# A change to a kernel

A Trainium2 kernel in Tile for eight cores. Each change is traced through the code before it is run; then its result is given, and at the end why.

## The inputs

From the reference program:

~~~python
kernel_name = 'mk_decoder_preln_d1_seqx_r4_574ece'
~~~

The reference program's inputs, by name, type and shape, before any split over the cores:

~~~text
x: bfloat16 [32, 100, 512]
ctx_512: bfloat16 [32, 361, 128]
L0_attn_wq: bfloat16 [512, 16, 128]
L0_attn_wk: bfloat16 [512, 16, 128]
L0_attn_wv: bfloat16 [512, 16, 128]
L0_attn_wo: bfloat16 [16, 128, 512]
L0_attn_q_scale: bfloat16 [128]
L0_attn_k_scale: bfloat16 [128]
L0_xattn_Wq: bfloat16 [512, 512]
L0_xattn_Wkv_expand: bfloat16 [1024, 128]
L0_xattn_Wout: bfloat16 [512, 512]
L0_ffn_Wg: bfloat16 [1408, 512]
L0_ffn_Wu: bfloat16 [1408, 512]
L0_ffn_Wd: bfloat16 [512, 1408]
L0_ffn_Wr: bfloat16 [8, 512]
L0_ffn_Ag: bfloat16 [8, 16, 512]
L0_ffn_Bg: bfloat16 [8, 1408, 16]
L0_ffn_Au: bfloat16 [8, 16, 512]
L0_ffn_Bu: bfloat16 [8, 1408, 16]
L0_ffn_Ad: bfloat16 [8, 16, 1408]
L0_ffn_Bd: bfloat16 [8, 512, 16]
~~~

## The kernel

This version passes the check below.

~~~python
from contextlib import ExitStack
import concourse.bass as bass
import concourse.tile as tile
from concourse import mybir
from concourse.masks import make_identity
BF = mybir.dt.bfloat16
HF = mybir.dt.float16
F32 = mybir.dt.float32
U32 = mybir.dt.uint32
ACT = mybir.ActivationFunctionType
ALU = mybir.AluOpType
AX = mybir.AxisListType
NB = 4
T = 100
TT = NB * T
D = 512
KT = 4
H = 16
DFF = 1408
NI = 11
def input_shard_spec():
    return {
        "x": (("core_a", "core_b", "hbm"), None, None),
        "ctx_512": (("core_a", "core_b", "hbm"), None, None),
    }
def win(b):
    return 128 if b < NB - 1 else T
def kernel(tc, ins, outs):
    nc = tc.nc
    ins = {k: v[tuple([slice(None)] * len(v.shape))] for k, v in ins.items()}
    out = outs[0][:, :, :]
    with ExitStack() as es:
        const = es.enter_context(tc.sbuf_pool(name="const", bufs=1))
        wts = es.enter_context(tc.sbuf_pool(name="wts", bufs=1))
        act = es.enter_context(tc.sbuf_pool(name="act", bufs=1))
        wk = es.enter_context(tc.sbuf_pool(name="wk", bufs=2))
        psum = es.enter_context(tc.psum_pool(name="psum", bufs=1))
        p1c = tc.sbuf_pool(name="p1", bufs=1)
        p1 = p1c.__enter__()
        NBUF = {"mm": 2, "rb": 2, "S": 2, "po": 2}
        def ps(tag, shape, dtype=F32):
            return psum.tile(shape, dtype, tag=tag, name="ps_" + tag, bufs=NBUF[tag])
        x_sb = act.tile([128, NB, D], BF, name="x_sb")
        for b in range(NB):
            nc.sync.dma_start(out=x_sb[:T, b, :], in_=ins["x"][b])
        wq, wk_, wv = [], [], []
        def load_qkv(hg, which):
            for lst, n in which:
                t = p1.tile([128, KT, 512], BF, name="w", tag="w" + n, bufs=3)
                src = ins["L0_attn_w" + n].rearrange("(k p) h d -> p k (h d)", p=128)
                nc.sync.dma_start(out=t[:], in_=src[:, :, hg * 512:(hg + 1) * 512])
                lst.append(t)
        load_qkv(0, ((wq, "q"), (wk_, "k"), (wv, "v")))
        qks = const.tile([128, 2], BF, name="qks")
        nc.scalar.dma_start(out=qks[:, 0:1], in_=ins["L0_attn_q_scale"].unsqueeze(1))
        nc.scalar.dma_start(out=qks[:, 1:2], in_=ins["L0_attn_k_scale"].unsqueeze(1))
        for hg in range(1, 4):
            load_qkv(hg, ((wq, "q"), (wk_, "k"), (wv, "v")))
        wo = wts.tile([128, H, D], BF, name="wo")
        for g in range(4):
            nc.sync.dma_start(out=wo[:, g * 4:g * 4 + 4, :],
                              in_=ins["L0_attn_wo"][g * 4:g * 4 + 4].rearrange("h d e -> d h e"))
        ctxT = act.tile([128, NB, 112], BF, name="ctxT")
        for b in range(NB):
            nc.sync.dma_start_transpose(out=ctxT[:, b:b + 1, :], in_=ins["ctx_512"][b, 0:112, :])
        wkvT = wts.tile([128, 1, 1024], BF, name="wkvT")
        nc.sync.dma_start_transpose(out=wkvT[:], in_=ins["L0_xattn_Wkv_expand"])
        wqT = wts.tile([128, KT, 512], BF, name="wqT")
        nc.sync.dma_start_transpose(out=wqT[:], in_=ins["L0_xattn_Wq"])
        woT = wts.tile([128, KT, 512], BF, name="woT")
        nc.sync.dma_start_transpose(out=woT[:], in_=ins["L0_xattn_Wout"])
        wrn = wk.tile([8, 512], BF, name="wrn", tag="wrn", bufs=1)
        nc.sync.dma_start(out=wrn[:], in_=ins["L0_ffn_Wr"])
        wgT = wts.tile([128, KT, DFF], BF, name="wgT")
        nc.sync.dma_start_transpose(out=wgT[:], in_=ins["L0_ffn_Wg"])
        wuT = wts.tile([128, KT, DFF], BF, name="wuT")
        nc.sync.dma_start_transpose(out=wuT[:], in_=ins["L0_ffn_Wu"])
        aT = {}
        for n in "gu":
            aT[n] = wts.tile([128, KT, 128], BF, name="aT" + n)
            nc.sync.dma_start_transpose(out=aT[n][:], in_=ins["L0_ffn_A" + n].rearrange("e r d -> (e r) d"))
        bT = {}
        for n in "gu":
            natb = wk.tile([128, NI, 8, 16], BF, name="natb", tag="natb", bufs=2)
            for e in range(8):
                nc.sync.dma_start(out=natb[:, :, e, :], in_=ins["L0_ffn_B" + n][e].rearrange("(i p) r -> p i r", p=128))
            bT[n] = wts.tile([128, NI, 128], BF, name="bT" + n)
            nc.sync.dma_start_transpose(out=bT[n][:], in_=natb[:].rearrange("p i e r -> p (i e r)"))
        adT = wts.tile([128, NI, 128], BF, name="adT")
        nc.sync.dma_start_transpose(out=adT[:], in_=ins["L0_ffn_Ad"].rearrange("e r f -> (e r) f"))
        wdT = wts.tile([128, NI, D], BF, name="wdT")
        nc.sync.dma_start_transpose(out=wdT[:], in_=ins["L0_ffn_Wd"])
        natbd = wk.tile([128, 4, 8, 16], BF, name="natbd", tag="natbd", bufs=1)
        for i in range(4):
            nc.sync.dma_start(out=natbd[:, i], in_=ins["L0_ffn_Bd"][:, i * 128:(i + 1) * 128, :].rearrange("e p r -> p e r"))
        bdT = wts.tile([128, 4, 128], BF, name="bdT")
        nc.sync.dma_start_transpose(out=bdT[:], in_=natbd[:].rearrange("p i e r -> p (i e r)"))
        sqk = const.tile([128, 1], F32, name="sqk")
        nc.vector.tensor_tensor(out=sqk[:], in0=qks[:, 0:1], in1=qks[:, 1:2], op=ALU.mult)
        identb = const.tile([128, 128], BF, name="identb")
        make_identity(nc, identb[:])
        identh = const.tile([128, 128], HF, name="identh")
        nc.vector.tensor_copy(out=identh[:], in_=identb[:])
        ones32 = const.tile([128, 32], BF, name="ones32")
        nc.vector.memset(ones32[:], 1.0)
        sel = const.tile([128, 128], HF, name="sel")
        nc.vector.memset(sel[:], 0.0)
        for j in range(4):
            nc.vector.memset(sel[32 * j:32 * j + 1, :], 1.0)
        maskz = const.tile([128, 4, T], F32, name="maskz")
        nc.gpsimd.memset(maskz[:], 0.0)
        maskb = const.tile([128, 4, T], HF, name="maskb")
        nc.gpsimd.affine_select(out=maskb[:], in_=maskz[:], pattern=[[0, 4], [-1, T]], compare_op=ALU.is_ge,
                                fill=-30000.0, base=0, channel_multiplier=1)
        eps6 = const.tile([128, 1], F32, name="eps6")
        nc.vector.memset(eps6[:], 1e-6)
        iota8 = const.tile([128, 8], F32, name="iota8")
        nc.gpsimd.iota(iota8[:], pattern=[[1, 8]], base=0, channel_multiplier=0, allow_small_or_imprecise_dtypes=True)
        mhalf = const.tile([128, 1], F32, name="mhalf")
        nc.vector.memset(mhalf[:], -0.5)
        nc.scalar.preload_act_table_set("natural_log_exp_and_others")
        def layernorm_T(src_b, dstT, b, tag):
            st = wk.tile([128, 6], F32, name="st", tag="st", bufs=4)
            nc.vector.bn_stats(out=st[:T], in_=src_b)
            mv = wk.tile([128, 2], F32, name="mv", tag="mv", bufs=4)
            nc.vector.bn_aggr(out=mv[:T], in_=st[:T])
            vv = wk.tile([128, 1], F32, name="vv", tag="vv", bufs=4)
            nc.vector.tensor_scalar(out=vv[:T], in0=mv[:T, 1:2], scalar1=1e-5, scalar2=None, op0=ALU.add)
            rs = wk.tile([128, 1], F32, name="rs", tag="rs", bufs=4)
            nc.gpsimd.tensor_tensor(out=rs[:T], in0=vv[:T], in1=mhalf[:T], op=ALU.pow)
            xn = wk.tile([128, D], HF, name="xn", tag="xn", bufs=2)
            nc.vector.tensor_scalar(out=xn[:T], in0=src_b, scalar1=mv[:T, 0:1], scalar2=rs[:T], op0=ALU.subtract,
                                    op1=ALU.mult)
            pt = ps(tag, [128, KT, T], HF)
            for k in range(KT):
                nc.tensor.transpose(pt[:, k, :], xn[:T, k * 128:(k + 1) * 128], identh[:T, :T])
            nc.vector.tensor_copy(out=dstT[:, :, b * T:(b + 1) * T], in_=pt[:])
        xnT = p1.tile([128, KT, TT], HF, name="xnT")
        for b in range(NB):
            layernorm_T(x_sb[:T, b, :], xnT, b, "po")
        oT = act.tile([128, H, TT], HF, name="oT")
        RW, HT, VS = {}, {}, {}
        def stage_qk(hg):
            for nm, w in (("q", wq[hg]), ("k", wk_[hg])):
                rw = p1.tile([128, 4, TT], HF, name="rw" + nm, tag="rw" + nm, bufs=2)
                for j in range(4):
                    p = ps("mm", [128, TT])
                    for k in range(KT):
                        nc.tensor.matmul(p[:], lhsT=w[:, k, j * 128:(j + 1) * 128], rhs=xnT[:, k, :], start=(k == 0),
                                         stop=(k == KT - 1))
                    nc.scalar.copy(out=rw[:, j, :], in_=p[:])
                RW[nm, hg] = rw
        def stage_norm(hg):
            for nm in ("q", "k"):
                rw = RW[nm, hg]
                sq = p1.tile([128, 4, TT], BF, name="sq", tag="sq", bufs=1)
                nc.vector.tensor_tensor(out=sq[:], in0=rw[:], in1=rw[:], op=ALU.mult)
                ss = ps("rb", [128, TT])
                for j in range(4):
                    nc.tensor.matmul(ss[32 * j:32 * j + 32, :], lhsT=ones32[:], rhs=sq[:, j, :], start=True, stop=True,
                                     skip_group_check=True)
                ln = p1.tile([128, TT], F32, name="ln", tag="ln", bufs=2)
                nc.scalar.activation(out=ln[:], in_=ss[:], func=ACT.Ln, bias=eps6[:], scale=1.0 / 128)
                rr = p1.tile([128, TT], HF, name="rr", tag="rr", bufs=2)
                nc.scalar.activation(out=rr[:], in_=ln[:], func=ACT.Exp, scale=-0.5)
                ht = p1.tile([128, 4, TT], HF, name="ht" + nm, tag="ht" + nm, bufs=2)
                for j in range(4):
                    R = ps("rb", [128, TT])
                    nc.tensor.matmul(R[:], lhsT=sel[32 * j:32 * j + 32, :], rhs=rr[32 * j:32 * j + 32, :], start=True,
                                     stop=True)
                    if nm == "q":
                        nc.vector.scalar_tensor_tensor(out=ht[:, j, :], in0=rw[:, j, :], scalar=sqk[:], in1=R[:],
                                                       op0=ALU.mult, op1=ALU.mult)
                    else:
                        nc.vector.tensor_tensor(out=ht[:, j, :], in0=rw[:, j, :], in1=R[:], op=ALU.mult)
                HT[nm, hg] = ht
        def stage_v(hg):
            v = p1.tile([128, NB, 512], HF, name="v", tag="v", bufs=2)
            for b in range(NB):
                p = ps("mm", [128, 512])
                for k in range(KT):
                    nc.tensor.matmul(p[:win(b)], lhsT=xnT[:, k, b * T:b * T + win(b)], rhs=wv[hg][:, k, :],
                                     start=(k == 0), stop=(k == KT - 1))
                nc.any.tensor_copy(out=v[:T, b, :], in_=p[:T])
            VS[hg] = v
        def stage_attn(hg, b):
            q, k, v = HT["q", hg], HT["k", hg], VS[hg]
            S = ps("S", [128, 4, T])
            for j in range(4):
                nc.tensor.matmul(S[:win(b), j, :], lhsT=q[:, j, b * T:b * T + win(b)], rhs=k[:, j, b * T:(b + 1) * T],
                                 start=True, stop=True)
            nm_ = wk.tile([128, 4], F32, name="nmx", tag="nmx", bufs=4)
            nc.vector.tensor_reduce(out=nm_[:T], in_=S[:T], axis=AX.X, op=ALU.max, negate=True)
            den = wk.tile([128, 4], F32, name="den", tag="den", bufs=4)
            P = wk.tile([128, 4, T], HF, name="P", tag="P", bufs=4)
            for j in range(4):
                nc.scalar.activation(out=P[:T, j, :], in_=S[:T, j, :], func=ACT.Exp, bias=nm_[:T, j:j + 1],
                                     accum_out=den[:T, j:j + 1])
            rden = wk.tile([128, 4], F32, name="rden", tag="rden", bufs=4)
            nc.vector.reciprocal(out=rden[:T], in_=den[:T])
            Pn = wk.tile([128, 4, T], HF, name="Pn", tag="Pn", bufs=4)
            nc.gpsimd.tensor_tensor(out=Pn[:T], in0=P[:T], in1=rden[:T].unsqueeze(2).to_broadcast([T, 4, T]), op=ALU.mult)
            pt = ps("po", [128, 4, T], HF)
            for j in range(4):
                nc.tensor.transpose(pt[:T, j, :], Pn[:T, j, :], identh[:T, :T])
            PT = wk.tile([128, 4, T], HF, name="PT", tag="PT", bufs=4)
            nc.vector.tensor_copy(out=PT[:T], in_=pt[:T])
            O = ps("po", [128, 4, T])
            for j in range(4):
                nc.tensor.matmul(O[:, j, :], lhsT=v[:T, b, j * 128:(j + 1) * 128], rhs=PT[:T, j, :], start=True,
                                 stop=True)
            nc.any.tensor_copy(out=oT[:, hg * 4:hg * 4 + 4, b * T:(b + 1) * T], in_=O[:])
        stage_qk(0)
        stage_norm(0)
        stage_v(0)
        for hg in range(1, 4):
            stage_qk(hg)
            for b in range(NB):
                stage_attn(hg - 1, b)
            stage_norm(hg)
            stage_v(hg)
        for b in range(NB):
            stage_attn(3, b)
        p1c.__exit__(None, None, None)
        late = es.enter_context(tc.sbuf_pool(name="late", bufs=1, reuse_waits="tile"))
        wrT = wts.tile([128, KT, 8], BF, name="wrT")
        pt = ps("po", [128, KT, 8], BF)
        for k in range(KT):
            nc.tensor.transpose(pt[:, k, :], wrn[:, k * 128:(k + 1) * 128], identb[:8, :8])
        nc.vector.tensor_copy(out=wrT[:], in_=pt[:])
        k2z = late.tile([128, 4, NB, 4, T], HF, name="k2z")
        nc.gpsimd.memset(k2z[:], 0.0)
        for m in range(4):
            p = ps("mm", [128, NB, T])
            nc.tensor.matmul(p[:], lhsT=wkvT[:, 0, m * 128:(m + 1) * 128], rhs=ctxT[:, :, 0:T], start=True, stop=True)
            for j in range(4):
                nc.any.tensor_copy(out=k2z[32 * j:32 * j + 32, m, :, j, :], in_=p[32 * j:32 * j + 32])
        v2 = late.tile([128, NB, H, 33], HF, name="v2")
        nc.vector.memset(v2[:, :, :, 32:33], 1.0)
        for b in range(NB):
            p = ps("mm", [128, 512])
            nc.tensor.matmul(p[:112], lhsT=ctxT[:, b, :], rhs=wkvT[:, 0, 512:1024], start=True, stop=True)
            nc.any.tensor_copy(out=v2[:T, b, :, 0:32], in_=p[:T].rearrange("p (h d) -> p h d", h=H))
        x1 = late.tile([128, NB, D], F32, name="x1")
        xn2T = late.tile([128, KT, TT], HF, name="xn2T")
        xn3T = late.tile([128, KT, TT], HF, name="xn3T")
        q2 = late.tile([128, 4, TT], HF, name="q2")
        masks = late.tile([128, 4, NB, 8], BF, name="masks")
        maskT = late.tile([128, 4, TT], BF, name="maskT")
        last_exp = [None]
        def stage_wo(b):
            p = ps("mm", [128, D])
            for h in range(H):
                nc.tensor.matmul(p[:win(b)], lhsT=oT[:, h, b * T:b * T + win(b)], rhs=wo[:, h, :], start=(h == 0),
                                 stop=(h == H - 1))
            nc.vector.tensor_tensor(out=x1[:T, b, :], in0=p[:T], in1=x_sb[:T, b, :], op=ALU.add)
            layernorm_T(x1[:T, b, :], xn2T, b, "rb")
        def stage_q2(h):
            c = slice(h * 200, h * 200 + 200)
            for m in range(4):
                p = ps("mm", [128, 200])
                for k in range(KT):
                    nc.tensor.matmul(p[:], lhsT=wqT[:, k, m * 128:(m + 1) * 128], rhs=xn2T[:, k, c], start=(k == 0),
                                     stop=(k == KT - 1))
                nc.scalar.mul(out=q2[:, m, c], in_=p[:], mul=float(32.0 ** -0.5))
        def stage_xattn(b):
            w = 128 if b % 2 == 0 else T
            at2 = wk.tile([128, H, 32], HF, name="at2", tag="at2")
            for mh in range(2):
                O2 = ps("rb", [128, 8, 33])
                for m in (2 * mh, 2 * mh + 1):
                    S = ps("S", [128, 4, T])
                    Sf = S[:w].rearrange("p a t -> p (a t)")
                    nc.tensor.matmul(Sf, lhsT=q2[:, m, b * T:b * T + w],
                                     rhs=k2z[:, m, b, :, :].rearrange("p a t -> p (a t)"), start=True, stop=False)
                    nc.tensor.matmul(Sf, lhsT=identh[:, 0:w], rhs=maskb[:].rearrange("p a t -> p (a t)"), start=False,
                                     stop=True)
                    nm_ = wk.tile([128, 4], F32, name="nmx", tag="nmx", bufs=4)
                    nc.vector.tensor_reduce(out=nm_[:T], in_=S[:T], axis=AX.X, op=ALU.max, negate=True)
                    P = wk.tile([128, 4, T], HF, name="P", tag="P", bufs=4)
                    for j in range(4):
                        nc.scalar.activation(out=P[:T, j, :], in_=S[:T, j, :], func=ACT.Exp, bias=nm_[:T, j:j + 1])
                    pt = ps("po", [128, 4, T], HF)
                    for j in range(4):
                        nc.tensor.transpose(pt[:T, j, :], P[:T, j, :], identh[:T, :T])
                    PT = wk.tile([128, 4, T], HF, name="PT", tag="PT", bufs=4)
                    nc.vector.tensor_copy(out=PT[:T], in_=pt[:T])
                    for j in range(4):
                        h = m * 4 + j
                        nc.tensor.matmul(O2[:T, h - 8 * mh, :], lhsT=PT[:T, j, :], rhs=v2[:T, b, h, :], start=True,
                                         stop=True)
                rden = wk.tile([128, 8, 1], F32, name="rden2", tag="rden2")
                nc.vector.reciprocal(out=rden[:T], in_=O2[:T, :, 32:33])
                nc.vector.tensor_tensor(out=at2[:T, 8 * mh:8 * mh + 8, :], in0=O2[:T, :, 0:32],
                                        in1=rden[:T].to_broadcast([T, 8, 32]), op=ALU.mult)
            pt = ps("po", [128, KT, T], HF)
            at2f = at2[:].rearrange("p h d -> p (h d)")
            for k in range(KT):
                nc.tensor.transpose(pt[:, k, :], at2f[:T, k * 128:(k + 1) * 128], identh[:T, :T])
            at2T = wk.tile([128, KT, T], HF, name="at2T", tag="at2T")
            nc.vector.tensor_copy(out=at2T[:], in_=pt[:])
            p = ps("mm", [128, D])
            for k in range(KT):
                nc.tensor.matmul(p[:T], lhsT=at2T[:, k, :], rhs=woT[:, k, :], start=(k == 0), stop=(k == KT - 1))
            nc.vector.tensor_tensor(out=x1[:T, b, :], in0=p[:T], in1=x1[:T, b, :], op=ALU.add)
            layernorm_T(x1[:T, b, :], xn3T, b, "po")
        def stage_router(b):
            p = ps("mm", [128, 8])
            for k in range(KT):
                nc.tensor.matmul(p[:T], lhsT=xn3T[:, k, b * T:b * T + T], rhs=wrT[:, k, :], start=(k == 0),
                                 stop=(k == KT - 1))
            mx = wk.tile([128, 1], F32, name="rmx", tag="rmx")
            nc.vector.tensor_reduce(out=mx[:T], in_=p[:T], axis=AX.X, op=ALU.max, negate=True)
            pr = wk.tile([128, 8], F32, name="pr", tag="pr")
            sm = wk.tile([128, 1], F32, name="sm", tag="sm")
            last_exp[0] = nc.scalar.activation(out=pr[:T], in_=p[:T], func=ACT.Exp, bias=mx[:T], accum_out=sm[:T])
            rsm = wk.tile([128, 1], F32, name="rsm", tag="rsm")
            nc.vector.reciprocal(out=rsm[:T], in_=sm[:T])
            nc.vector.tensor_scalar(out=pr[:T], in0=pr[:T], scalar1=rsm[:T], scalar2=None, op0=ALU.mult)
            m8 = wk.tile([128, 8], F32, name="m8", tag="m8")
            nc.vector.max(out=m8[:T], in_=pr[:T])
            ix = wk.tile([128, 8], U32, name="ix", tag="ix")
            nc.vector.max_index(out=ix[:T], in_max=m8[:T], in_values=pr[:T])
            ixf = wk.tile([128, 2], F32, name="ixf", tag="ixf")
            nc.vector.tensor_copy(out=ixf[:T], in_=ix[:T, 0:2])
            m1 = wk.tile([128, 8], F32, name="m1", tag="m1")
            nc.vector.tensor_scalar(out=masks[:T, 0, b, :], in0=iota8[:T], scalar1=ixf[:T, 0:1], scalar2=2.0,
                                    op0=ALU.is_equal, op1=ALU.mult)
            nc.vector.tensor_scalar(out=m1[:T], in0=iota8[:T], scalar1=ixf[:T, 1:2], scalar2=2.0, op0=ALU.is_equal,
                                    op1=ALU.mult)
            nc.vector.tensor_tensor(out=masks[:T, 1, b, :], in0=m1[:T], in1=masks[:T, 0, b, :], op=ALU.subtract)
            nc.vector.tensor_scalar(out=masks[:T, 2, b, :], in0=masks[:T, 0, b, :], scalar1=m8[:T, 0:1], scalar2=None,
                                    op0=ALU.mult)
            nc.vector.tensor_scalar(out=masks[:T, 3, b, :], in0=m1[:T], scalar1=m8[:T, 1:2], scalar2=None, op0=ALU.mult)
            me = wk.tile([128, 32, 16], BF, name="me", tag="me")
            nc.vector.tensor_copy(out=me[:T].rearrange("p (k e) r -> p k e r", k=4),
                                  in_=masks[:T, :, b, :].unsqueeze(3).to_broadcast([T, 4, 8, 16]))
            mp = ps("mm", [128, 4, T])
            for kd in range(4):
                nc.tensor.matmul(mp[:, kd, :], lhsT=me[:T, kd * 8:(kd + 1) * 8, :].rearrange("p e r -> p (e r)"),
                                 rhs=identb[:T, :T], start=True, stop=True)
            nc.any.tensor_copy(out=maskT[:, :, b * T:(b + 1) * T], in_=mp[:])
        for b in range(NB):
            stage_wo(b)
        for h in range(2):
            stage_q2(h)
            for b in (2 * h, 2 * h + 1):
                stage_xattn(b)
                stage_router(b)
        tm = late.tile([128, 2, 2, TT], BF, name="tm")
        hb = late.tile([128, NI, TT], BF, name="hb")
        mine = late.tile([128, NB, D], BF, name="mine")
        first_silu = [None]
        for h in range(2):
            c = slice(h * 200, h * 200 + 200)
            tp = ps("mm", [128, 2, 200])
            for s in range(2):
                for k in range(KT):
                    nc.tensor.matmul(tp[:, s, :], lhsT=aT["gu"[s]][:, k, :], rhs=xn3T[:, k, c], start=(k == 0),
                                     stop=(k == KT - 1))
            for v in range(2):
                nc.vector.tensor_tensor(out=tm[:, :, v, c], in0=tp[:],
                                        in1=maskT[:, v, c].unsqueeze(1).to_broadcast([128, 2, 200]), op=ALU.mult)
            dacc = ps("po", [128, 2, 200])
            for i in range(NI):
                GU = ps("S" if i % 2 else "rb", [128, 2, 200])
                for v in range(3):
                    for s, wT, bt in ((0, wgT, bT["g"]), (1, wuT, bT["u"])):
                        if v == 0:
                            for k in range(KT):
                                nc.tensor.matmul(GU[:, s, :], lhsT=wT[:, k, i * 128:(i + 1) * 128], rhs=xn3T[:, k, c],
                                                 start=(k == 0 and s == 0), stop=(k == KT - 1), skip_group_check=True)
                        else:
                            nc.tensor.matmul(GU[:, s, :], lhsT=bt[:, i, :], rhs=tm[:, s, v - 1, c], start=False, stop=True,
                                             skip_group_check=True)
                    sg = wk.tile([128, 200], BF, name="sg", tag="sg", bufs=4)
                    si = nc.scalar.activation(out=sg[:], in_=GU[:, 0, :], func=ACT.Silu)
                    if first_silu[0] is None:
                        first_silu[0] = si
                        tc.add_manual_dep(si.ins, last_exp[0].ins.name,
                                          mybir.DependencyInfo(mybir.DependencyClass.NoSync, mybir.DependencyReason.DATA),
                                          reason="activation table order")
                    if v == 0:
                        nc.vector.tensor_tensor(out=hb[:, i, c], in0=sg[:], in1=GU[:, 1, :], op=ALU.mult)
                    else:
                        hv = wk.tile([128, 200], BF, name="hv", tag="hv", bufs=4)
                        nc.vector.tensor_tensor(out=hv[:], in0=sg[:], in1=GU[:, 1, :], op=ALU.mult)
                        nc.tensor.matmul(dacc[:, v - 1, :], lhsT=adT[:, i, :], rhs=hv[:], start=(i == 0 and v == 1),
                                         stop=(i == NI - 1), skip_group_check=True)
            dm = wk.tile([128, 2, 200], BF, name="dm", tag="dm")
            nc.vector.tensor_tensor(out=dm[:], in0=dacc[:], in1=maskT[:, 2:4, c], op=ALU.mult)
            for b in (2 * h, 2 * h + 1):
                p = ps("mm", [128, D])
                o = (b % 2) * T
                for i in range(NI):
                    nc.tensor.matmul(p[:T], lhsT=hb[:, i, b * T:(b + 1) * T], rhs=wdT[:, i, :], start=(i == 0), stop=False)
                for v in range(2):
                    nc.tensor.matmul(p[:T], lhsT=dm[:, v, o:o + T], rhs=bdT[:].rearrange("p a b -> p (a b)"),
                                     start=False, stop=(v == 1))
                nc.vector.tensor_tensor(out=mine[:T, b, :], in0=p[:T], in1=x1[:T, b, :], op=ALU.add)
        for b in range(NB):
            every = late.tile([128, 8, D], BF, name="every", tag="every", bufs=2)
            with tc.collective(replica_groups=[list(range(8))], shared_outs=[every[:T]], sems=1) as cc:
                (recv,) = cc.sems
                inc = cc.remote_dma_broadcast_einops(every[:T], mine[:T, b, :], remote_sem=recv, repeat="R p f -> S p R f")
                cc.wait_inc(recv, inc, acquire=[every[:T]])
            nc.sync.dma_start(out=out.rearrange("(r b) t d -> t r b d", r=8)[:, :, b, :], in_=every[:T])
~~~

## The check

Each version is built for the chip and then run in the instruction-level simulator with its race detector on. The run must end, and the outputs must be finite and agree with the reference within bounds. A version can fail by a data race, a semaphore race, a deadlock, NaN or inf, wrong values, a read of memory that it has not written, or a refusal by the build. The simulator fills memory that was never written with NaN and refuses most reads of bytes that still belong to an earlier tile. Tile gives a tile its slot at its first write; tiles of one tag take their slots in the order in which the code first writes them, while other ready work may be reordered; a deadlock over slots is found when the kernel is built.

## Change 1, to the kernel above

~~~diff
--- before.py
+++ after.py
@@ -150,30 +150,41 @@
                                          stop=(k == KT - 1))
                     nc.scalar.copy(out=rw[:, j, :], in_=p[:])
                 RW[nm, hg] = rw
+        RQ = {}
         def stage_norm(hg):
-            for nm in ("q", "k"):
-                rw = RW[nm, hg]
-                sq = p1.tile([128, 4, TT], BF, name="sq", tag="sq", bufs=1)
-                nc.vector.tensor_tensor(out=sq[:], in0=rw[:], in1=rw[:], op=ALU.mult)
-                ss = ps("rb", [128, TT])
+            rw = RW["q", hg]
+            sq = p1.tile([128, 4, TT], BF, name="sqq", tag="sqq", bufs=1)
+            nc.gpsimd.tensor_tensor(out=sq[:], in0=rw[:], in1=rw[:], op=ALU.mult)
+            sst = ps("rb", [128, NB, 4])
+            for b in range(NB):
                 for j in range(4):
-                    nc.tensor.matmul(ss[32 * j:32 * j + 32, :], lhsT=ones32[:], rhs=sq[:, j, :], start=True, stop=True,
-                                     skip_group_check=True)
-                ln = p1.tile([128, TT], F32, name="ln", tag="ln", bufs=2)
-                nc.scalar.activation(out=ln[:], in_=ss[:], func=ACT.Ln, bias=eps6[:], scale=1.0 / 128)
-                rr = p1.tile([128, TT], HF, name="rr", tag="rr", bufs=2)
-                nc.scalar.activation(out=rr[:], in_=ln[:], func=ACT.Exp, scale=-0.5)
-                ht = p1.tile([128, 4, TT], HF, name="ht" + nm, tag="ht" + nm, bufs=2)
-                for j in range(4):
-                    R = ps("rb", [128, TT])
-                    nc.tensor.matmul(R[:], lhsT=sel[32 * j:32 * j + 32, :], rhs=rr[32 * j:32 * j + 32, :], start=True,
-                                     stop=True)
-                    if nm == "q":
-                        nc.vector.scalar_tensor_tensor(out=ht[:, j, :], in0=rw[:, j, :], scalar=sqk[:], in1=R[:],
-                                                       op0=ALU.mult, op1=ALU.mult)
-                    else:
-                        nc.vector.tensor_tensor(out=ht[:, j, :], in0=rw[:, j, :], in1=R[:], op=ALU.mult)
-                HT[nm, hg] = ht
+                    nc.tensor.matmul(sst[:win(b), b, j:j + 1], lhsT=sq[:, j, b * T:b * T + win(b)], rhs=ones32[:, 0:1],
+                                     start=True, stop=True)
+            lq = wk.tile([128, NB * 4], F32, name="lq", tag="lq")
+            nc.scalar.activation(out=lq[:T], in_=sst[:T].rearrange("p b j -> p (b j)"), func=ACT.Ln, bias=eps6[:T],
+                                 scale=1.0 / 128)
+            rq = wk.tile([128, NB, 4], F32, name="rq", tag="rq")
+            nc.scalar.activation(out=rq[:T].rearrange("p b j -> p (b j)"), in_=lq[:T], func=ACT.Exp, scale=-0.5)
+            RQ[hg] = rq
+            rw = RW["k", hg]
+            sq = p1.tile([128, 4, TT], BF, name="sqk", tag="sqk", bufs=1)
+            nc.vector.tensor_tensor(out=sq[:], in0=rw[:], in1=rw[:], op=ALU.mult)
+            ss = ps("rb", [128, TT])
+            for j in range(4):
+                nc.tensor.matmul(ss[32 * j:32 * j + 32, :], lhsT=ones32[:], rhs=sq[:, j, :], start=True, stop=True,
+                                 skip_group_check=True)
+            ln = p1.tile([128, TT], F32, name="ln", tag="ln", bufs=1)
+            nc.scalar.activation(out=ln[:], in_=ss[:], func=ACT.Ln, bias=eps6[:], scale=1.0 / 128)
+            rr = p1.tile([128, TT], HF, name="rr", tag="rr", bufs=1)
+            nc.scalar.activation(out=rr[:], in_=ln[:], func=ACT.Exp, scale=-0.5)
+            ht = p1.tile([128, 4, TT], HF, name="htk", tag="htk", bufs=2)
+            for j in range(4):
+                R = ps("rb", [128, TT])
+                nc.tensor.matmul(R[:], lhsT=sel[32 * j:32 * j + 32, :], rhs=rr[32 * j:32 * j + 32, :], start=True,
+                                 stop=True)
+                nc.vector.scalar_tensor_tensor(out=ht[:, j, :], in0=rw[:, j, :], scalar=sqk[:], in1=R[:],
+                                               op0=ALU.mult, op1=ALU.mult)
+            HT["k", hg] = ht
         def stage_v(hg):
             v = p1.tile([128, NB, 512], HF, name="v", tag="v", bufs=2)
             for b in range(NB):
@@ -184,18 +195,20 @@
                 nc.any.tensor_copy(out=v[:T, b, :], in_=p[:T])
             VS[hg] = v
         def stage_attn(hg, b):
-            q, k, v = HT["q", hg], HT["k", hg], VS[hg]
+            q, k, v, rq = RW["q", hg], HT["k", hg], VS[hg], RQ[hg]
             S = ps("S", [128, 4, T])
             for j in range(4):
                 nc.tensor.matmul(S[:win(b), j, :], lhsT=q[:, j, b * T:b * T + win(b)], rhs=k[:, j, b * T:(b + 1) * T],
                                  start=True, stop=True)
             nm_ = wk.tile([128, 4], F32, name="nmx", tag="nmx", bufs=4)
             nc.vector.tensor_reduce(out=nm_[:T], in_=S[:T], axis=AX.X, op=ALU.max, negate=True)
+            nb_ = wk.tile([128, 4], F32, name="nbx", tag="nbx", bufs=4)
+            nc.vector.tensor_tensor(out=nb_[:T], in0=nm_[:T], in1=rq[:T, b, :], op=ALU.mult)
             den = wk.tile([128, 4], F32, name="den", tag="den", bufs=4)
             P = wk.tile([128, 4, T], HF, name="P", tag="P", bufs=4)
             for j in range(4):
-                nc.scalar.activation(out=P[:T, j, :], in_=S[:T, j, :], func=ACT.Exp, bias=nm_[:T, j:j + 1],
-                                     accum_out=den[:T, j:j + 1])
+                nc.scalar.activation(out=P[:T, j, :], in_=S[:T, j, :], func=ACT.Exp, bias=nb_[:T, j:j + 1],
+                                     scale=rq[:T, b, j:j + 1], accum_out=den[:T, j:j + 1])
             rden = wk.tile([128, 4], F32, name="rden", tag="rden", bufs=4)
             nc.vector.reciprocal(out=rden[:T], in_=den[:T])
             Pn = wk.tile([128, 4, T], HF, name="Pn", tag="Pn", bufs=4)
@@ -210,6 +223,38 @@
                 nc.tensor.matmul(O[:, j, :], lhsT=v[:T, b, j * 128:(j + 1) * 128], rhs=PT[:T, j, :], start=True,
                                  stop=True)
             nc.any.tensor_copy(out=oT[:, hg * 4:hg * 4 + 4, b * T:(b + 1) * T], in_=O[:])
+        k2z = act.tile([128, 4, NB, 4, T], HF, name="k2z")
+        nc.gpsimd.memset(k2z[:], 0.0)
+        wrT = wts.tile([128, KT, 8], BF, name="wrT")
+        v2 = act.tile([128, NB, H, 33], HF, name="v2")
+        def stage_kv2():
+            pt = ps("po", [128, KT, 8], BF)
+            for k in range(KT):
+                nc.tensor.transpose(pt[:, k, :], wrn[:, k * 128:(k + 1) * 128], identb[:8, :8])
+            nc.vector.tensor_copy(out=wrT[:], in_=pt[:])
+            for m in range(4):
+                p = ps("mm", [128, NB, T])
+                nc.tensor.matmul(p[:], lhsT=wkvT[:, 0, m * 128:(m + 1) * 128], rhs=ctxT[:, :, 0:T], start=True, stop=True)
+                for j in range(4):
+                    nc.any.tensor_copy(out=k2z[32 * j:32 * j + 32, m, :, j, :], in_=p[32 * j:32 * j + 32])
+            nc.vector.memset(v2[:, :, :, 32:33], 1.0)
+            for b in range(NB):
+                p = ps("mm", [128, 512])
+                nc.tensor.matmul(p[:112], lhsT=ctxT[:, b, :], rhs=wkvT[:, 0, 512:1024], start=True, stop=True)
+                nc.any.tensor_copy(out=v2[:T, b, :, 0:32], in_=p[:T].rearrange("p (h d) -> p h d", h=H))
+        x1 = act.tile([128, NB, D], F32, name="x1")
+        WOP = {}
+        def stage_wo_a(b):
+            p = ps(("mm", "rb")[b % 2], [128, D])
+            WOP[b] = p
+            for h in range(12):
+                nc.tensor.matmul(p[:T], lhsT=oT[:, h, b * T:(b + 1) * T], rhs=wo[:, h, :], start=(h == 0),
+                                 stop=False)
+        def stage_wo_b(b):
+            p = WOP[b]
+            for h in range(12, H):
+                nc.tensor.matmul(p[:T], lhsT=oT[:, h, b * T:(b + 1) * T], rhs=wo[:, h, :], start=False, stop=(h == H - 1))
+            nc.vector.tensor_tensor(out=x1[:T, b, :], in0=p[:T], in1=x_sb[:T, b, :], op=ALU.add)
         stage_qk(0)
         stage_norm(0)
         stage_v(0)
@@ -219,52 +264,35 @@
                 stage_attn(hg - 1, b)
             stage_norm(hg)
             stage_v(hg)
-        for b in range(NB):
-            stage_attn(3, b)
+        stage_attn(3, 0)
+        stage_attn(3, 1)
+        stage_kv2()
+        stage_wo_a(0)
+        stage_attn(3, 2)
+        stage_wo_a(1)
+        stage_attn(3, 3)
+        for b in range(NB):
+            if b >= 2:
+                stage_wo_a(b)
+            stage_wo_b(b)
         p1c.__exit__(None, None, None)
         late = es.enter_context(tc.sbuf_pool(name="late", bufs=1, reuse_waits="tile"))
-        wrT = wts.tile([128, KT, 8], BF, name="wrT")
-        pt = ps("po", [128, KT, 8], BF)
-        for k in range(KT):
-            nc.tensor.transpose(pt[:, k, :], wrn[:, k * 128:(k + 1) * 128], identb[:8, :8])
-        nc.vector.tensor_copy(out=wrT[:], in_=pt[:])
-        k2z = late.tile([128, 4, NB, 4, T], HF, name="k2z")
-        nc.gpsimd.memset(k2z[:], 0.0)
-        for m in range(4):
-            p = ps("mm", [128, NB, T])
-            nc.tensor.matmul(p[:], lhsT=wkvT[:, 0, m * 128:(m + 1) * 128], rhs=ctxT[:, :, 0:T], start=True, stop=True)
-            for j in range(4):
-                nc.any.tensor_copy(out=k2z[32 * j:32 * j + 32, m, :, j, :], in_=p[32 * j:32 * j + 32])
-        v2 = late.tile([128, NB, H, 33], HF, name="v2")
-        nc.vector.memset(v2[:, :, :, 32:33], 1.0)
-        for b in range(NB):
-            p = ps("mm", [128, 512])
-            nc.tensor.matmul(p[:112], lhsT=ctxT[:, b, :], rhs=wkvT[:, 0, 512:1024], start=True, stop=True)
-            nc.any.tensor_copy(out=v2[:T, b, :, 0:32], in_=p[:T].rearrange("p (h d) -> p h d", h=H))
-        x1 = late.tile([128, NB, D], F32, name="x1")
         xn2T = late.tile([128, KT, TT], HF, name="xn2T")
         xn3T = late.tile([128, KT, TT], HF, name="xn3T")
         q2 = late.tile([128, 4, TT], HF, name="q2")
         masks = late.tile([128, 4, NB, 8], BF, name="masks")
         maskT = late.tile([128, 4, TT], BF, name="maskT")
         last_exp = [None]
-        def stage_wo(b):
-            p = ps("mm", [128, D])
-            for h in range(H):
-                nc.tensor.matmul(p[:win(b)], lhsT=oT[:, h, b * T:b * T + win(b)], rhs=wo[:, h, :], start=(h == 0),
-                                 stop=(h == H - 1))
-            nc.vector.tensor_tensor(out=x1[:T, b, :], in0=p[:T], in1=x_sb[:T, b, :], op=ALU.add)
-            layernorm_T(x1[:T, b, :], xn2T, b, "rb")
-        def stage_q2(h):
-            c = slice(h * 200, h * 200 + 200)
+        def stage_q2(b):
+            layernorm_T(x1[:T, b, :], xn2T, b, "po")
+            p = ps("mm", [128, 4, T])
             for m in range(4):
-                p = ps("mm", [128, 200])
                 for k in range(KT):
-                    nc.tensor.matmul(p[:], lhsT=wqT[:, k, m * 128:(m + 1) * 128], rhs=xn2T[:, k, c], start=(k == 0),
-                                     stop=(k == KT - 1))
-                nc.scalar.mul(out=q2[:, m, c], in_=p[:], mul=float(32.0 ** -0.5))
+                    nc.tensor.matmul(p[:, m, :], lhsT=wqT[:, k, m * 128:(m + 1) * 128], rhs=xn2T[:, k, b * T:(b + 1) * T],
+                                     start=(k == 0), stop=(k == KT - 1))
+            nc.scalar.mul(out=q2[:, :, b * T:(b + 1) * T], in_=p[:], mul=float(32.0 ** -0.5))
         def stage_xattn(b):
-            w = 128 if b % 2 == 0 else T
+            w = T
             at2 = wk.tile([128, H, 32], HF, name="at2", tag="at2")
             for mh in range(2):
                 O2 = ps("rb", [128, 8, 33])
@@ -340,13 +368,13 @@
                 nc.tensor.matmul(mp[:, kd, :], lhsT=me[:T, kd * 8:(kd + 1) * 8, :].rearrange("p e r -> p (e r)"),
                                  rhs=identb[:T, :T], start=True, stop=True)
             nc.any.tensor_copy(out=maskT[:, :, b * T:(b + 1) * T], in_=mp[:])
-        for b in range(NB):
-            stage_wo(b)
-        for h in range(2):
-            stage_q2(h)
-            for b in (2 * h, 2 * h + 1):
-                stage_xattn(b)
-                stage_router(b)
+        stage_q2(0)
+        stage_q2(1)
+        for b in range(NB):
+            stage_xattn(b)
+            if b + 2 < NB:
+                stage_q2(b + 2)
+            stage_router(b)
         tm = late.tile([128, 2, 2, TT], BF, name="tm")
         hb = late.tile([128, NI, TT], BF, name="hb")
         mine = late.tile([128, NB, D], BF, name="mine")
@@ -362,31 +390,48 @@
                 nc.vector.tensor_tensor(out=tm[:, :, v, c], in0=tp[:],
                                         in1=maskT[:, v, c].unsqueeze(1).to_broadcast([128, 2, 200]), op=ALU.mult)
             dacc = ps("po", [128, 2, 200])
-            for i in range(NI):
+            GUS = {}
+            def base(i):
                 GU = ps("S" if i % 2 else "rb", [128, 2, 200])
-                for v in range(3):
-                    for s, wT, bt in ((0, wgT, bT["g"]), (1, wuT, bT["u"])):
-                        if v == 0:
-                            for k in range(KT):
-                                nc.tensor.matmul(GU[:, s, :], lhsT=wT[:, k, i * 128:(i + 1) * 128], rhs=xn3T[:, k, c],
-                                                 start=(k == 0 and s == 0), stop=(k == KT - 1), skip_group_check=True)
-                        else:
-                            nc.tensor.matmul(GU[:, s, :], lhsT=bt[:, i, :], rhs=tm[:, s, v - 1, c], start=False, stop=True,
-                                             skip_group_check=True)
-                    sg = wk.tile([128, 200], BF, name="sg", tag="sg", bufs=4)
-                    si = nc.scalar.activation(out=sg[:], in_=GU[:, 0, :], func=ACT.Silu)
-                    if first_silu[0] is None:
-                        first_silu[0] = si
-                        tc.add_manual_dep(si.ins, last_exp[0].ins.name,
-                                          mybir.DependencyInfo(mybir.DependencyClass.NoSync, mybir.DependencyReason.DATA),
-                                          reason="activation table order")
-                    if v == 0:
-                        nc.vector.tensor_tensor(out=hb[:, i, c], in0=sg[:], in1=GU[:, 1, :], op=ALU.mult)
-                    else:
-                        hv = wk.tile([128, 200], BF, name="hv", tag="hv", bufs=4)
-                        nc.vector.tensor_tensor(out=hv[:], in0=sg[:], in1=GU[:, 1, :], op=ALU.mult)
-                        nc.tensor.matmul(dacc[:, v - 1, :], lhsT=adT[:, i, :], rhs=hv[:], start=(i == 0 and v == 1),
-                                         stop=(i == NI - 1), skip_group_check=True)
+                GUS[i] = GU
+                for s, wT in ((0, wgT), (1, wuT)):
+                    for k in range(KT):
+                        nc.tensor.matmul(GU[:, s, :], lhsT=wT[:, k, i * 128:(i + 1) * 128], rhs=xn3T[:, k, c],
+                                         start=(k == 0 and s == 0), stop=(k == KT - 1), skip_group_check=True)
+            def lora(i, v):
+                for s, bt in ((0, bT["g"]), (1, bT["u"])):
+                    nc.tensor.matmul(GUS[i][:, s, :], lhsT=bt[:, i, :], rhs=tm[:, s, v - 1, c], start=False, stop=True,
+                                     skip_group_check=True)
+            def glu(i, v, dst):
+                sg = wk.tile([128, 200], BF, name="sg", tag="sg", bufs=4)
+                si = nc.scalar.activation(out=sg[:], in_=GUS[i][:, 0, :], func=ACT.Silu)
+                if first_silu[0] is None:
+                    first_silu[0] = si
+                    tc.add_manual_dep(si.ins, last_exp[0].ins.name,
+                                      mybir.DependencyInfo(mybir.DependencyClass.NoSync, mybir.DependencyReason.DATA),
+                                      reason="activation table order")
+                nc.vector.tensor_tensor(out=dst, in0=sg[:], in1=GUS[i][:, 1, :], op=ALU.mult)
+            HV = {}
+            def glu_v(i, v):
+                HV[i, v] = wk.tile([128, 200], BF, name="hv", tag="hv", bufs=4)
+                glu(i, v, HV[i, v][:])
+            def down(i, v):
+                nc.tensor.matmul(dacc[:, v - 1, :], lhsT=adT[:, i, :], rhs=HV[i, v][:], start=(i == 0 and v == 1),
+                                 stop=(i == NI - 1), skip_group_check=True)
+            for n in range(NI + 3):
+                if 0 <= n - 2 < NI:
+                    lora(n - 2, 2)
+                    glu_v(n - 2, 2)
+                if 0 <= n - 1 < NI:
+                    lora(n - 1, 1)
+                    glu_v(n - 1, 1)
+                if n < NI:
+                    base(n)
+                    glu(n, 0, hb[:, n, c])
+                if 0 <= n - 2 < NI:
+                    down(n - 2, 1)
+                if 0 <= n - 3 < NI:
+                    down(n - 3, 2)
             dm = wk.tile([128, 2, 200], BF, name="dm", tag="dm")
             nc.vector.tensor_tensor(out=dm[:], in0=dacc[:], in1=maskT[:, 2:4, c], op=ALU.mult)
             for b in (2 * h, 2 * h + 1):
~~~

### Trace

1. Hunks, in order.
 - `stage_norm`: the q half becomes per-token statistics. New tiles are `sqq` and `sqk` (p1, bufs 1), `sst` (tag rb), and `lq` and `rq` (wk, two slots). Tag `htq` is gone, and `ln` and `rr` drop to bufs 1.
 - `stage_attn`: raw q enters the scores, and `nbx` and `scale=rq` enter the Exp.
 - New section: `k2z`, `v2` and `x1` move into `act`, with `stage_kv2`, `stage_wo_a` and `stage_wo_b` (tags mm, rb, po).
 - Order: group 3 of attention is interleaved with kv2 and wo.
 - `stage_q2` works per b in one mm bank, and `stage_xattn` uses `w = T`.
 - FFN: the i loop is pipelined through `base`, `lora`, `glu_v` and `down`.

2. Is `sst` written where it is read? `sst[:win(b), b, j:j+1]` takes lhsT `sq[:, j, b*T:b*T+win(b)]` and rhs `ones32[:, 0:1]`. For b=0 the columns are 0..127, for b=2 they are 200..327, and for b=3 they are 300..399 with 100 rows. Each output is a [128 or 100, 1] sum over head dim, with both operands bf16. Every matmul has `start=True, stop=True`, so a later start clears bits only. The PSUM page of the Trainium skill states that `first_mm` clears bits and not data, so earlier columns survive. The read is `sst[:T]`: 16 columns over 100 rows, all written.

3. Is the softmax algebra unchanged? Before, q carried its norm and `sqk`. Now k carries `sqk` and its own norm, and q is raw. `nm_` is -max(S) and `nb_` is `nm_ * rq`. The Exp evaluates S·rq − max(S)·rq. `rq` is Exp(−0.5·Ln(...)), which is positive, so the maximum position holds and every exponent is at most about 0. `rq[:T, b, j:j+1]` is a per-partition fp32 column for token and head, matching S's rows. The ScalarE page gives scale and bias as [128,1] pointers, so the form is legal.

4. Raw q now lives longer. `rwq` has two slots: group 0 takes slot 0 and group 1 takes slot 1. `stage_qk(2)` asks for slot 0 after `stage_attn(0, 0..3)` has been issued. `stage_qk(3)` asks for slot 1 after group 1's attention. `rq` has two slots: `stage_norm(2)` reuses group 0's after the same attention calls. No wait points backward. `sqq`, `sqk`, `ln` and `rr` with one slot only serialise, since each has its readers before the next writer.

5. Does splitting wo deadlock a tag? `stage_kv2` takes eight mm tiles, all consumed inside it. `stage_wo_a(0)` takes one mm bank and holds it. `stage_attn(3, 2)` takes only S and po. `stage_wo_a(1)` holds one rb bank, and `stage_attn(3, 3)` again takes no mm or rb. Then `stage_wo_b(0)` and `stage_wo_b(1)` finish. b=2 takes mm and b=3 takes rb. `stage_wo_a` reads heads 0..11 of `oT`, written by groups 0..2; heads 12..15 come in `stage_wo_b` after `stage_attn(3, b)`. The start is on h=0 only, and nothing else touches that bank between.

6. Moved buffers. `k2z` is zeroed whole, then `stage_kv2` fills rows 32j for slot j, as before. `v2` gets its ones column and then 32 columns per head over rows 0..99, read as `v2[:T, ...]`. `wrT` is written in `stage_kv2`, long before the router. `x1` is written by `stage_wo_b` before `layernorm_T` reads it.

7. q2 per batch. Four groups share one bank at `p[:, m, :]`, 4·100·4 = 1600 bytes. Group m=1's start clears bits after m=0's four matmuls, so m=0 loses no pending sum. `stage_q2(0)` and `stage_q2(1)` precede `stage_xattn(0)`, and `stage_q2(2)` follows it. Each `stage_xattn(b)` reads only `q2` columns b·100..b·100+99, so `w = T` avoids the next batch's columns. Reads of S stop at T.

8. FFN pipeline, PSUM. n=0: base(0) in rb, glu(0). n=1: lora(0,1), glu_v(0,1), base(1) in S. n=2: lora(0,2), lora(1,1), base(2) in rb, down(0,1). n=4: base(4) wants the slot of base(0), last read by glu_v(0,2) at n=2. n=13: lora is finished, down(11,1) is excluded and down(10,2) runs. Each lora follows the previous glu's read of the same tile, so the in-place sum keeps the order base, v=1, v=2.

9. `hv` has four slots. The write order is (0,1); (0,2),(1,1); (1,2),(2,1); and so on. At n, (n-2,2) and (n-1,1) take the slots of (n-4,2) and (n-3,1), both consumed by down at n-1. In `dacc` the only start is down(0,1) at n=2. down(0,2) at n=3 finds clear bits and overwrites, then accumulates. Every (i, v) pair is issued once.

10. Space, in bytes per partition while p1 is open, with small tiles rounded to 32.
 - `wts`: 72000. `const`: 3392.
 - `act`: 17792 + 12800 + 4224 + 8192 = 43008.
 - `wk`: 31424 + 384 = 31808.
 - `p1`: 36864 weights, 3200 `xnT`, 12800 `rw`, 6400 squares, 2400 `ln`/`rr`, 6400 `htk`, 8192 v = 76256.
 - Sum: 226464. The passing code gave 206464.

11. Which limit applies? The SBUF page gives 224 KiB active (229376) and about 208 KiB (212992) once the software descriptor scratch is set aside. The sum is 2912 below the first and 13472 above the second. The kernel issues its plain and transposing DMAs from `nc.sync` and `nc.scalar`. The queue behind `remote_dma_broadcast_einops` and the scratch actually reserved are not printed. With `ln` and `rr` at two slots the sum would be 228864, only 512 below the full 224 KiB. The cut to one slot therefore suits a layout against the larger figure; it would not suffice against the smaller one. This place stays open, and it is the main risk.

12. Remaining places. The new GpSimd multiply reads and writes SBUF only. The vector product for `nb_` has two SBUF inputs, both starting at partition 0. The manual edge from the first Silu to `last_exp` is intact, and the routers still come earlier in the code.

13. Weighing. Dataflow, slots, PSUM groups and values all close. The riskiest new access is the lengthened read of raw q, closed by `stage_qk(hg)` being issued after `stage_attn(hg - 2, b)`. The one threat is a build refusal for space if 16 KiB of scratch is withheld. The forecast leans narrowly to a pass, with that refusal as the alternative.

Verdict before the run: it passes the check (chance of passing: 56 in 100).

### Result

The version was refused by the build.

~~~text
ValueError: Not enough space for pool "p1" with 74.46875 kb per partition, max_allocated=0 in MemoryType.SB. There was 61.15625 kb per partition left
Pool allocated at kernel.py:49
~~~

## Trying a fix

Steps 10 and 11 found this fault. The message's 74.46875 kb for "p1" is step 10's 76256 bytes, and its 61.15625 kb left is 62624, so the smaller limit of step 11 applies and 13632 bytes must go. `x1` can follow p1's last read (8192), and `sq` and `htk` can each give up a slot (6400).

~~~diff
--- before.py
+++ after.py
@@ -154,5 +154,5 @@
         def stage_norm(hg):
             rw = RW["q", hg]
-            sq = p1.tile([128, 4, TT], BF, name="sqq", tag="sqq", bufs=1)
+            sq = p1.tile([128, 4, TT], BF, name="sq", tag="sq", bufs=1)
             nc.gpsimd.tensor_tensor(out=sq[:], in0=rw[:], in1=rw[:], op=ALU.mult)
             sst = ps("rb", [128, NB, 4])
@@ -168,5 +168,5 @@
             RQ[hg] = rq
             rw = RW["k", hg]
-            sq = p1.tile([128, 4, TT], BF, name="sqk", tag="sqk", bufs=1)
+            sq = p1.tile([128, 4, TT], BF, name="sq", tag="sq", bufs=1)
             nc.vector.tensor_tensor(out=sq[:], in0=rw[:], in1=rw[:], op=ALU.mult)
             ss = ps("rb", [128, TT])
@@ -178,5 +178,5 @@
             rr = p1.tile([128, TT], HF, name="rr", tag="rr", bufs=1)
             nc.scalar.activation(out=rr[:], in_=ln[:], func=ACT.Exp, scale=-0.5)
-            ht = p1.tile([128, 4, TT], HF, name="htk", tag="htk", bufs=2)
+            ht = p1.tile([128, 4, TT], HF, name="htk", tag="htk", bufs=1)
             for j in range(4):
                 R = ps("rb", [128, TT])
@@ -243,5 +243,4 @@
                 nc.tensor.matmul(p[:112], lhsT=ctxT[:, b, :], rhs=wkvT[:, 0, 512:1024], start=True, stop=True)
                 nc.any.tensor_copy(out=v2[:T, b, :, 0:32], in_=p[:T].rearrange("p (h d) -> p h d", h=H))
-        x1 = act.tile([128, NB, D], F32, name="x1")
         WOP = {}
         def stage_wo_a(b):
@@ -272,10 +271,11 @@
         stage_wo_a(1)
         stage_attn(3, 3)
+        p1c.__exit__(None, None, None)
+        late = es.enter_context(tc.sbuf_pool(name="late", bufs=1, reuse_waits="tile"))
+        x1 = late.tile([128, NB, D], F32, name="x1")
         for b in range(NB):
             if b >= 2:
                 stage_wo_a(b)
             stage_wo_b(b)
-        p1c.__exit__(None, None, None)
-        late = es.enter_context(tc.sbuf_pool(name="late", bufs=1, reuse_waits="tile"))
         xn2T = late.tile([128, KT, TT], HF, name="xn2T")
         xn3T = late.tile([128, KT, TT], HF, name="xn3T")
~~~

The patch frees 14592 bytes against 13632 needed, leaving 960. `late` then takes about 53728 bytes, well inside what p1 leaves. `stage_attn(hg - 1, b)` reads the old `htk` before `stage_norm(hg)` writes the next, and both squares are summed before their slot is reused, so no wait points backward. `x1` is first written after p1's last reader. The remaining risk is a fault in the rest of change 1 that the refusal hid. Chance of passing: 82 in 100.

The patched version passed the check.

The pass confirms the shortage and the patch, which cures the fault for the check; the patched version was not run on a chip. It gives up the second `htk` slot and the separate square tiles, so the writes of the shared slots wait for the earlier readers. No run tested the three cuts apart. By the byte count, `natb` with one slot (2816) could replace the `htk` cut; this is untested.

## Why change 1 failed

The rule is the SBUF page's: 224 KiB active less a 16 KiB descriptor scratch, about 208 KiB for all pools open at one moment. Before the change `k2z`, `v2` and `x1` sat in `late`, opened only after `p1c.__exit__`, so they never lived beside `p1`. Inside `p1` the change returned only 5600 bytes net: 6400 for `htq` and 2400 for `ln` and `rr`, less 3200 for the second square tile.

On a chip. The build refuses this version, so no program exists and nothing reaches a chip.

The trace in hindsight. Step 11 went wrong, after step 10 had counted correctly. It found the sum 13472 above the smaller limit, then wrote "This place stays open". It leaned to the larger figure because "The cut to one slot therefore suits a layout against the larger figure", which infers the limit from the change's own design. Nor does it follow: by the step's own numbers the sum without that cut, 228864, fits the larger figure too. It also weighed the queues of the printed DMAs, while the SBUF page's size table subtracts the 16 KiB for trn2 with no condition on the issuing queue.

Under that rule the passing sum of 206464 fits with 6528 bytes to spare, and step 10's growth of 20000 cannot. The message's shortage of 13632 is 160 bytes more than step 11's 13472, so by step 10's sums the space the build gives is 160 bytes under 212992; this does not alter the outcome. That settled the refusal before the run. Step 13 then ranked as a mere alternative a fault that the build is bound to meet. The patched version kept the rest of the change and passed, which agrees with steps 5, 7 and 8.

To carry over. When a change adds tiles to a pool, or moves them into one that is open together with others, add up all pools open at that moment and hold the sum against the SBUF page's trn2 figure of about 208 KiB, with the scratch already taken off.
